# A change to a kernel

A Trainium2 kernel in Tile for eight cores. Each change is traced through the code before it is run; then its result is given, and at the end why.

## The inputs

From the reference program:

~~~python
kernel_name = 'mk_adj_preln_d2_adj_512_702b9b'
_drawn_inputs = setup_float32
def setup_float32(seed: int = 0):
    np.random.seed(seed)
    _w = jnp.asarray
    def _rec_inputs():
        import jax
        import jax.numpy as jnp
        _gk = jax.random.key(0)
        x = -0.0002928 + 1 * jax.random.normal(jax.random.fold_in(_gk, 1), (4096, 512), jnp.float32)
        _w = (1.0 + jnp.arange(4096, dtype=jnp.float32)) ** -0.5
        _w = _w / _w.mean()
        _pij = jnp.clip(0.00195312 * _w[:, None] * _w[None, :], 0.0, 1.0)
        _a = jax.random.uniform(jax.random.fold_in(_gk, 2), (4096, 4096)) < _pij
        _af = _a.astype(jnp.float32)
        adj = _af
        return x, adj
    x, adj = _rec_inputs()
    def _L0_gnn_setup():
        import jax, jax.numpy as jnp
        import numpy as np
        N = 8192
        D_IN = 512
        D_OUT = 512
        NEG_BIG = -9000000000000000.0
        key = jax.random.key(0)
        kx, ka, kw, kb, kn, ke = jax.random.split(key, 6)
        x = jax.random.normal(kx, (N, D_IN), dtype=jnp.float32)
        adj = (jax.random.uniform(ka, (N, N)) > 0.9).astype(jnp.float32)
        stdv = 1.0 / np.sqrt(D_OUT)
        weight = jax.random.uniform(kw, (D_IN, D_OUT), minval=-stdv, maxval=stdv, dtype=jnp.float32)
        bias = jax.random.uniform(kb, (D_OUT,), minval=-stdv, maxval=stdv, dtype=jnp.float32)
        node_w = jax.random.uniform(kn, (D_IN, 1), minval=-1.0, maxval=1.0, dtype=jnp.float32)
        stdv_e = 1.0 / np.sqrt(D_IN)
        edge_w = jax.random.uniform(ke, (D_IN, D_IN), minval=-stdv_e, maxval=stdv_e, dtype=jnp.float32)
        return {'x': x, 'adj': adj, 'weight': weight, 'bias': bias, 'node_w': node_w, 'edge_w': edge_w}
    _L0_gnn_all = _L0_gnn_setup()
    _L0_gnn_in = {k: v for k, v in _L0_gnn_all.items() if k in ('weight', 'bias', 'node_w', 'edge_w', )}
    del _L0_gnn_all
    def _L1_gnn_setup():
        import jax, jax.numpy as jnp
        import numpy as np
        key = jax.random.key(0)
        k1, k2, k3 = jax.random.split(key, 3)
        N, D_in, D_out = (8192, 512, 512)
        features = jax.random.normal(k1, (N, D_in), dtype=jnp.float32)
        adj = jax.random.uniform(k2, (N, N), dtype=jnp.float32)
        limit = float(np.sqrt(6.0 / (D_in + D_out)))
        weight = jax.random.uniform(k3, (D_in, D_out), dtype=jnp.float32, minval=-limit, maxval=limit)
        return {'features': features, 'adj': adj, 'weight': weight}
    _L1_gnn_all = _L1_gnn_setup()
    _L1_gnn_in = {k: v for k, v in _L1_gnn_all.items() if k in ('weight', )}
    del _L1_gnn_all
    return {
        "x": x,
        "adj": adj,
        "L0_gnn_weight": _L0_gnn_in["weight"],
        "L0_gnn_bias": _L0_gnn_in["bias"],
        "L0_gnn_node_w": _L0_gnn_in["node_w"],
        "L0_gnn_edge_w": _L0_gnn_in["edge_w"],
        "L1_gnn_weight": _L1_gnn_in["weight"],
    }
def setup_float32(seed=0):
    import zlib
    import numpy as np
    out = dict(_drawn_inputs(seed))
    spreads = {}
    factors = {'L0_gnn_weight': 29.767, 'L0_gnn_node_w': 28.863, 'L0_gnn_edge_w': 35.327}
    for name, (base, spread) in spreads.items():
        noise = np.random.default_rng([zlib.crc32(name.encode()), seed]).standard_normal(out[name].shape)
        drawn = base * np.exp(spread * noise) if base else spread * noise
        out[name] = jnp.asarray(drawn.astype(out[name].dtype))
    for name, factor in factors.items():
        out[name] = (out[name] * factor).astype(out[name].dtype)
    return out
def setup_inputs():
    return {k: jnp.asarray(v).astype(jnp.bfloat16) for k, v in setup_float32(0).items()}
~~~

## The kernel

This version passes the check below.

~~~python
import concourse.bass as bass
from concourse import mybir
BF = mybir.dt.bfloat16
F32 = mybir.dt.float32
ALU = mybir.AluOpType
ACT = mybir.ActivationFunctionType
AX = mybir.AxisListType
ALL = [list(range(8))]
def input_shard_spec():
    cores = ("core_a", "core_b", "hbm")
    return {"x": (cores, None), "adj": (cores, None)}
def kernel(tc, ins, outs):
    nc = tc.nc
    x, adj, out = ins["x"], ins["adj"], outs[0]
    w0, b0 = ins["L0_gnn_weight"], ins["L0_gnn_bias"]
    nw, ew, w1 = ins["L0_gnn_node_w"], ins["L0_gnn_edge_w"], ins["L1_gnn_weight"]
    from contextlib import ExitStack
    with ExitStack() as ctx:
        big = ctx.enter_context(tc.sbuf_pool(name="big", bufs=1))
        wk = ctx.enter_context(tc.sbuf_pool(name="wk", bufs=1))
        ps = ctx.enter_context(tc.psum_pool(name="ps", bufs=1))
        g1 = [big.tile([128, 8, 512], BF, name=f"g1_{t}") for t in range(4)]
        g2 = [big.tile([128, 8, 512], BF, name=f"g2_{t}") for t in range(4)]
        lg_all = big.tile([128, 8, 4], F32, name="lg_all")
        adjT = [big.tile([128, 16, 128], F32, name=f"adjT{t}") for t in range(4)]
        adjn = [big.tile([128, 4096], BF, name=f"adjn{t}") for t in range(4)]
        xs = big.tile([128, 2, 2, 512], BF, name="xs")
        x1s = [big.tile([128, 512], F32, name=f"x1_{t}") for t in range(4)]
        hhT = [big.tile([128, 4, 128], BF, name=f"hhT{t}") for t in range(4)]
        nwb = big.tile([128, 512], BF, name="nwb")
        bb = big.tile([128, 512], BF, name="bb")
        idf = big.tile([128, 128], F32, name="idf")
        ones = big.tile([128, 128], F32, name="ones")
        lg = big.tile([128, 4], F32, name="lg")
        lgm = big.tile([128, 1], F32, name="lgm")
        att = big.tile([128, 4], F32, name="att")
        eps = big.tile([128, 1], F32, name="eps")
        nc.vector.memset(eps[:], 1e-5)
        small = big.tile([128, 64], F32, name="small")
        def wload(w, nm):
            t = wk.tile([128, 2, 2, 512], BF, name=nm, tag="w", bufs=2)
            return t, nc.sync.dma_start(out=t[:], in_=w.rearrange("(kb p e) n -> p kb e n", p=128, e=2))
        nc.sync.dma_start(out=xs[:], in_=x.rearrange("(b p e) f -> p b e f", p=128, e=2))
        ewt, _ = wload(ew, "ewt")
        w0t, _ = wload(w0, "w0t")
        nc.scalar.dma_start(out=nwb[:], in_=nw[:, :].rearrange("k o -> (o k)").unsqueeze(0).to_broadcast([128, 512]))
        nc.scalar.dma_start(out=bb[:], in_=b0[:].unsqueeze(0).to_broadcast([128, 512]))
        adjr = adj.rearrange("(b p e) j -> b e p j", p=128, e=2)
        for t in range(4):
            nc.sync.dma_start(out=adjn[t][:], in_=adjr[t // 2, t % 2])
        nc.gpsimd.memset(ones[:], 1.0)
        nc.gpsimd.memset(idf[:], 0.0)
        nc.gpsimd.affine_select(out=idf[:], in_=idf[:], compare_op=ALU.not_equal, fill=1.0, base=0,
                                pattern=[[-1, 128]], channel_multiplier=1)
        def layernorm_stats(src, tag):
            st = wk.tile([128, 6], F32, name="st", tag="st", bufs=3)
            mv = wk.tile([128, 2], F32, name="mv", tag="mv", bufs=6)
            rs = wk.tile([128, 2], F32, name="rs", tag="rs", bufs=6)
            nc.vector.bn_stats(st[:], src)
            nc.vector.bn_aggr(mv[:], st[:])
            nc.scalar.activation(rs[:, 0:1], mv[:, 1:2], ACT.Ln, bias=eps[:], scale=1.0)
            nc.scalar.activation(rs[:, 0:1], rs[:, 0:1], ACT.Exp, scale=-0.5)
            nc.vector.scalar_tensor_tensor(rs[:, 1:2], mv[:, 0:1], -1.0, rs[:, 0:1], ALU.mult, ALU.mult)
            return rs
        def transpose_rows(h):
            pt = ps.tile([128, 2, 128], F32, name="pt", tag="tr", bufs=2)
            for kb in range(2):
                nc.tensor.transpose(pt[:, kb], h[:].bitcast(F32)[:, kb * 128:(kb + 1) * 128], idf[:])
            hT = wk.tile([128, 2, 128], F32, name="hT", tag="hT", bufs=4)
            nc.vector.tensor_copy(hT[:], pt[:])
            return hT[:].bitcast(BF).rearrange("p kb (i e) -> p kb i e", e=2)
        def adj_transposes(t):
            for q in range(4):
                pt = ps.tile([128, 4, 128], F32, name="pt", tag="tr", bufs=2)
                for s in range(4):
                    B = q * 4 + s
                    nc.tensor.transpose(pt[:, s], adjn[t][:].bitcast(F32)[:, B * 128:(B + 1) * 128], idf[:])
                if q % 2:
                    nc.scalar.activation(adjT[t][:, q * 4:q * 4 + 4], pt[:], ACT.Copy)
                else:
                    nc.vector.tensor_copy(adjT[t][:, q * 4:q * 4 + 4], pt[:])
            nc.vector.tensor_scalar(adjn[t][:], adjn[t][:], 0.0, -9e15, ALU.is_le, ALU.mult)
        def pairs(ap):
            return ap.bitcast(BF).rearrange("p B (i e) -> p B i e", e=2)
        cc = tc.collective(replica_groups=ALL, shared_outs=[g[:] for g in g1 + g2] + [lg_all[:]], sems=9)
        c = cc.__enter__()
        s1 = c.sems
        def send(c, dst, src, sem):
            inc = c.remote_dma_broadcast_einops(dst[:], src, remote_sem=sem, repeat="R p f -> S p R f")
            c.wait_inc(sem, inc, acquire=[dst[:]])
        hTs, hrs = [], []
        for t in range(4):
            xt = xs[:, t // 2, t % 2]
            rs = layernorm_stats(xt, t)
            hrs.append(rs)
            h = wk.tile([128, 512], BF, name="h", tag="h", bufs=2)
            nc.scalar.activation(h[:], xt, ACT.Relu, bias=rs[:, 1:2], scale=rs[:, 0:1])
            hT = transpose_rows(h)
            hTs.append(hT)
            pm = ps.tile([128, 4, 128], F32, name="pm", tag="s", bufs=3)
            for kc in range(4):
                for k in range(4):
                    nc.tensor.matmul(pm[:, kc], ewt[:, k // 2, k % 2, kc * 128:(kc + 1) * 128],
                                     hT[:, k // 2, :, k % 2], start=(k == 0), stop=(k == 3))
            nc.scalar.activation(hhT[t][:], pm[:], ACT.Copy)
            send(c, g1[t], hhT[t][:].rearrange("p a b -> p (a b)"), s1[t])
        for t in range(4):
            pm = ps.tile([128, 512], F32, name="pm", tag="s", bufs=3)
            for k in range(4):
                nc.tensor.matmul(pm[:], hTs[t][:, k // 2, :, k % 2], w0t[:, k // 2, k % 2],
                                 start=(k == 0), stop=(k == 3))
            sp = wk.tile([128, 512], BF, name="sp", tag="sp", bufs=4)
            nc.scalar.activation(sp[:], pm[:], ACT.Copy)
            send(c, g2[t], sp[:], s1[4 + t])
        for t in range(4):
            xt = xs[:, t // 2, t % 2]
            hf = wk.tile([128, 512], F32, name="hf", tag="hf", bufs=1)
            nc.scalar.activation(hf[:], xt, ACT.Relu, bias=hrs[t][:, 1:2], scale=hrs[t][:, 0:1])
            nc.vector.tensor_tensor_reduce(hf[:], hf[:], nwb[:], 1.0, 0.0, ALU.mult, ALU.add, lg[:, t:t + 1])
        send(c, lg_all, lg[:], s1[8])
        cc.__exit__(None, None, None)
        w1t, _ = wload(w1, "w1t")
        adj_transposes(0)
        adj_transposes(1)
        masked = {}
        cmax = {}
        def scores(t, pieces=(0, 1, 2, 3)):
            if t not in masked:
                masked[t] = {}
                cmax[t] = wk.tile([128, 8], F32, name="cmax", tag="cmax", bufs=2)
            negv = adjn[t][:].rearrange("p (c b j e) -> p b e c j", b=2, e=2, c=8)
            for pc in pieces:
                for hf in range(2):
                    pm = ps.tile([128, 4, 128], F32, name="pm", tag="s", bufs=3)
                    for k in range(4):
                        nc.tensor.matmul(
                            pm[:], hhT[t][:, k],
                            g1[pc][:].rearrange("p c (k j) -> p k c j", k=4)[:, k, hf * 4:hf * 4 + 4],
                            start=(k == 0), stop=(k == 3))
                    mk = wk.tile([128, 4, 128], F32, name="mk", tag="mk", bufs=14)
                    nc.vector.tensor_tensor_reduce(
                        mk[:], pm[:], negv[:, pc // 2, pc % 2, hf * 4:hf * 4 + 4], 1.0, -3.0e38,
                        ALU.add, ALU.max, cmax[t][:, hf * 4 + pc:hf * 4 + pc + 1])
                    masked[t][(pc, hf)] = mk
        rsum = {}
        def softmax(t):
            nmx = wk.tile([128, 1], F32, name="nmx", tag="nmx", bufs=2)
            nc.vector.tensor_reduce(nmx[:], cmax[t][:], AX.X, ALU.max, negate=True)
            sums = wk.tile([128, 8], F32, name="sums", tag="sums", bufs=2)
            pv = adjn[t][:].rearrange("p (c b j e) -> p b e c j", b=2, e=2, c=8)
            for hf in range(2):
                for pc in range(4):
                    nc.scalar.activation(pv[:, pc // 2, pc % 2, hf * 4:hf * 4 + 4], masked[t][(pc, hf)][:],
                                         ACT.Exp, bias=nmx[:], scale=1.0,
                                         accum_out=sums[:, hf * 4 + pc:hf * 4 + pc + 1])
            rsum[t] = sums
        def attend(t):
            acc = ps.tile([128, 512], F32, name="acc", tag="acc", bufs=3)
            for q in range(4):
                pt = ps.tile([128, 4, 128], F32, name="pt", tag="tr", bufs=2)
                for s in range(4):
                    B = q * 4 + s
                    nc.tensor.transpose(pt[:, s], adjn[t][:].bitcast(F32)[:, B * 128:(B + 1) * 128], idf[:])
                PT = wk.tile([128, 4, 128], F32, name="PT", tag="PT", bufs=4)
                nc.vector.tensor_tensor(PT[:].bitcast(BF), pt[:].bitcast(BF),
                                        adjT[t][:, q * 4:q * 4 + 4].bitcast(BF), ALU.mult)
                PTv = pairs(PT[:])
                for s in range(4):
                    B = q * 4 + s
                    for e in range(2):
                        nc.tensor.matmul(acc[:], PTv[:, s, :, e], g2[(B % 2) * 2 + e][:, B // 2],
                                         start=(B == 0 and e == 0), stop=(B == 15 and e == 1))
            return acc
        def node_softmax():
            mx = small
            nc.vector.tensor_reduce(lgm[:], lg_all[:].rearrange("p a b -> p (a b)"), AX.X, ALU.max)
            p1 = ps.tile([128, 512], F32, name="p1", tag="tr", bufs=2)
            nc.tensor.transpose(p1[0:1, 0:128], lgm[:], idf[:])
            nc.vector.tensor_reduce(mx[0:1, 0:1], p1[0:1, 0:128], AX.X, ALU.max, negate=True)
            p2 = ps.tile([128, 512], F32, name="p2", tag="tr", bufs=2)
            nc.tensor.matmul(p2[:, 0:1], ones[0:1, :], mx[0:1, 0:1], start=True, stop=True)
            nc.vector.tensor_copy(mx[:, 1:2], p2[:, 0:1])
            nc.scalar.activation(mx[:, 16:48], lg_all[:].rearrange("p a b -> p (a b)"), ACT.Exp,
                                 bias=mx[:, 1:2], scale=1.0, accum_out=mx[:, 2:3])
            p3 = ps.tile([128, 512], F32, name="p3", tag="tr", bufs=2)
            nc.tensor.matmul(p3[:, 0:1], ones[:], mx[:, 2:3], start=True, stop=True)
            nc.vector.reciprocal(mx[:, 3:4], p3[:, 0:1])
            nc.scalar.activation(mx[:, 8:12], lg[:], ACT.Exp, bias=mx[:, 1:2], scale=1.0)
            nc.vector.tensor_scalar(att[:], mx[:, 8:12], mx[:, 3:4], None, ALU.mult)
        def finish0(t, acc, c, sem):
            sc = wk.tile([128, 2], F32, name="sc", tag="sc", bufs=2)
            nc.vector.tensor_reduce(sc[:, 0:1], rsum[t][:], AX.X, ALU.add)
            nc.vector.reciprocal(sc[:, 1:2], sc[:, 0:1])
            nc.vector.tensor_tensor(sc[:, 0:1], sc[:, 1:2], att[:, t:t + 1], ALU.mult)
            xb = wk.tile([128, 512], F32, name="xb", tag="xb", bufs=1)
            nc.gpsimd.tensor_tensor(xb[:], xs[:, t // 2, t % 2], bb[:], ALU.add)
            nc.vector.scalar_tensor_tensor(x1s[t][:], acc[:], sc[:, 0:1], xb[:], ALU.mult, ALU.add)
            rs = layernorm_stats(x1s[t][:], t)
            h2 = wk.tile([128, 512], BF, name="h2", tag="h", bufs=2)
            nc.scalar.activation(h2[:], x1s[t][:], ACT.Relu, bias=rs[:, 1:2], scale=rs[:, 0:1])
            hT = transpose_rows(h2)
            pm = ps.tile([128, 512], F32, name="pm", tag="s", bufs=3)
            for k in range(4):
                nc.tensor.matmul(pm[:], hT[:, k // 2, :, k % 2], w1t[:, k // 2, k % 2],
                                 start=(k == 0), stop=(k == 3))
            hw = wk.tile([128, 512], BF, name="hw", tag="sp", bufs=4)
            nc.scalar.activation(hw[:], pm[:], ACT.Copy)
            send(c, g1[t], hw[:], sem)
        for pc in range(4):
            scores(0, (pc,))
        softmax(0)
        scores(1)
        softmax(1)
        adj_transposes(2)
        node_softmax()
        a0 = attend(0)
        scores(2)
        softmax(2)
        adj_transposes(3)
        a1 = attend(1)
        scores(3)
        softmax(3)
        cc = tc.collective(replica_groups=ALL, shared_outs=[g[:] for g in g1], sems=4)
        c = cc.__enter__()
        finish0(0, a0, c, c.sems[0])
        finish0(1, a1, c, c.sems[1])
        a2 = attend(2)
        finish0(2, a2, c, c.sems[2])
        a3 = attend(3)
        finish0(3, a3, c, c.sems[3])
        cc.__exit__(None, None, None)
        accs = {}
        def layer1(t, pieces, first, last):
            if first:
                accs[t] = ps.tile([128, 512], F32, name="acc", tag="acc", bufs=3)
            aT = pairs(adjT[t][:])
            todo = [(pc, cr) for pc in pieces for cr in range(8)]
            for i, (pc, cr) in enumerate(todo):
                nc.tensor.matmul(accs[t][:], aT[:, cr * 2 + pc // 2, :, pc % 2], g1[pc][:, cr],
                                 start=(first and i == 0), stop=(last and i == len(todo) - 1))
        cc = tc.collective(replica_groups=ALL, shared_outs=[g[:] for g in g2], sems=4)
        c = cc.__enter__()
        outr = out.rearrange("(c b p e) f -> b e p c f", p=128, e=2, c=8)
        def finish1(t):
            o = wk.tile([128, 512], BF, name="o", tag="sp", bufs=4)
            nc.vector.scalar_tensor_tensor(o[:], accs[t][:], 0.0, x1s[t][:], ALU.max, ALU.add)
            send(c, g2[t], o[:], c.sems[t])
            nc.sync.dma_start(out=outr[t // 2, t % 2], in_=g2[t][:])
        layer1(0, (0, 1, 2), True, False)
        layer1(1, (0, 1, 2), True, False)
        layer1(0, (3,), False, True)
        finish1(0)
        layer1(1, (3,), False, True)
        finish1(1)
        layer1(2, (0, 1, 2, 3), True, True)
        finish1(2)
        layer1(3, (0, 1, 2, 3), True, True)
        finish1(3)
        cc.__exit__(None, None, None)
~~~

## The check

Each version is built for the chip and then run in the instruction-level simulator with its race detector on. The run must end, and the outputs must be finite and agree with the reference within bounds. A version can fail by a data race, a semaphore race, a deadlock, NaN or inf, wrong values, a read of memory that it has not written, or a refusal by the build. The simulator fills memory that was never written with NaN and refuses most reads of bytes that still belong to an earlier tile. Tile gives a tile its slot at its first write; tiles of one tag take their slots in the order in which the code first writes them, while other ready work may be reordered; a deadlock over slots is found when the kernel is built. The race detector takes semaphore waits and drains, with what follows from them, as order. Queue order serves between TensorE's matmuls and transposes, except in the row-tile case below; on another engine it does not order a compute instruction's write after an earlier compute instruction's read, whatever the distance. It also counts as data races, when nothing orders them, two engines on one PSUM bank and 32-partition quadrant, reads included; two matmuls from different row tiles of one tiling mode into one bank and quadrant; and two Pool instructions in which different Q7 cores both read or both write the same 16 partitions, the cores being counted from each operand's start partition. A wait on an engine's compute instruction covers its earlier compute instructions. Most reads of SBUF or PSUM bytes last written under another tensor's name are refused, padding included.

## Change 1, to the kernel above

~~~diff
--- before.py
+++ after.py
@@ -2,6 +2,8 @@
 from concourse import mybir
 BF = mybir.dt.bfloat16
 F32 = mybir.dt.float32
+I32 = mybir.dt.int32
+PE = mybir.EngineType.PE
 ALU = mybir.AluOpType
 ACT = mybir.ActivationFunctionType
 AX = mybir.AxisListType
@@ -19,6 +21,7 @@
         big = ctx.enter_context(tc.sbuf_pool(name="big", bufs=1))
         wk = ctx.enter_context(tc.sbuf_pool(name="wk", bufs=1))
         ps = ctx.enter_context(tc.psum_pool(name="ps", bufs=1))
+        ctx.enter_context(tc.manual_schedule(engines={PE}))
         g1 = [big.tile([128, 8, 512], BF, name=f"g1_{t}") for t in range(4)]
         g2 = [big.tile([128, 8, 512], BF, name=f"g2_{t}") for t in range(4)]
         lg_all = big.tile([128, 8, 4], F32, name="lg_all")
@@ -34,34 +37,53 @@
         lg = big.tile([128, 4], F32, name="lg")
         lgm = big.tile([128, 1], F32, name="lgm")
         att = big.tile([128, 4], F32, name="att")
-        eps = big.tile([128, 1], F32, name="eps")
-        nc.vector.memset(eps[:], 1e-5)
         small = big.tile([128, 64], F32, name="small")
         def wload(w, nm):
             t = wk.tile([128, 2, 2, 512], BF, name=nm, tag="w", bufs=2)
-            return t, nc.sync.dma_start(out=t[:], in_=w.rearrange("(kb p e) n -> p kb e n", p=128, e=2))
-        nc.sync.dma_start(out=xs[:], in_=x.rearrange("(b p e) f -> p b e f", p=128, e=2))
-        ewt, _ = wload(ew, "ewt")
-        w0t, _ = wload(w0, "w0t")
-        nc.scalar.dma_start(out=nwb[:], in_=nw[:, :].rearrange("k o -> (o k)").unsqueeze(0).to_broadcast([128, 512]))
-        nc.scalar.dma_start(out=bb[:], in_=b0[:].unsqueeze(0).to_broadcast([128, 512]))
+            nc.sync.dma_start(out=t[:], in_=w.rearrange("(kb p e) n -> p kb e n", p=128, e=2))
+            return t
+        def after(load, *insts):
+            for i in insts:
+                tc.add_manual_dep(load.ins, i.ins.name, mybir.DependencyInfo(
+                    mybir.DependencyClass.Sync, mybir.DependencyReason.DATA), reason="DMA order")
         adjr = adj.rearrange("(b p e) j -> b e p j", p=128, e=2)
-        for t in range(4):
-            nc.sync.dma_start(out=adjn[t][:], in_=adjr[t // 2, t % 2])
+        def adj_load(t, *insts):
+            after(nc.sync.dma_start(out=adjn[t][:], in_=adjr[t // 2, t % 2]), *insts)
+        xr = x.rearrange("(b p e) f -> b e p f", p=128, e=2)
+        for t in range(4):
+            nc.sync.dma_start(out=xs[:, t // 2, t % 2], in_=xr[t // 2, t % 2])
+        ewt = wload(ew, "ewt")
+        adj_load(0)
+        w0t = wload(w0, "w0t")
         nc.gpsimd.memset(ones[:], 1.0)
         nc.gpsimd.memset(idf[:], 0.0)
         nc.gpsimd.affine_select(out=idf[:], in_=idf[:], compare_op=ALU.not_equal, fill=1.0, base=0,
                                 pattern=[[-1, 128]], channel_multiplier=1)
-        def layernorm_stats(src, tag):
-            st = wk.tile([128, 6], F32, name="st", tag="st", bufs=3)
-            mv = wk.tile([128, 2], F32, name="mv", tag="mv", bufs=6)
-            rs = wk.tile([128, 2], F32, name="rs", tag="rs", bufs=6)
-            nc.vector.bn_stats(st[:], src)
-            nc.vector.bn_aggr(mv[:], st[:])
-            nc.scalar.activation(rs[:, 0:1], mv[:, 1:2], ACT.Ln, bias=eps[:], scale=1.0)
-            nc.scalar.activation(rs[:, 0:1], rs[:, 0:1], ACT.Exp, scale=-0.5)
-            nc.vector.scalar_tensor_tensor(rs[:, 1:2], mv[:, 0:1], -1.0, rs[:, 0:1], ALU.mult, ALU.mult)
-            return rs
+        def rsqrt(y, v, n):
+            tmp = wk.tile([128, 4], F32, name="tmp", tag="tmp", bufs=6)
+            nc.vector.tensor_scalar(tmp[:, 0:n].bitcast(I32), v.bitcast(I32), 1, None, ALU.logical_shift_right)
+            nc.vector.tensor_scalar(y.bitcast(I32), tmp[:, 0:n].bitcast(I32), -1.0, float(0x5F3759DF), ALU.mult, ALU.add)
+            for _ in range(3):
+                if n == 1:
+                    nc.vector.scalar_tensor_tensor(tmp[:, 0:1], y, v, y, ALU.mult, ALU.mult)
+                else:
+                    nc.vector.tensor_tensor(tmp[:, 0:n], y, y, ALU.mult)
+                    nc.vector.tensor_tensor(tmp[:, 0:n], tmp[:, 0:n], v, ALU.mult)
+                nc.vector.tensor_scalar(tmp[:, 0:n], tmp[:, 0:n], -0.5, 1.5, ALU.mult, ALU.add)
+                nc.vector.tensor_tensor(y, y, tmp[:, 0:n], ALU.mult)
+        def layernorm_stats(srcs):
+            n = len(srcs)
+            mv = wk.tile([128, n, 2], F32, name="mv", tag=f"mv{n}", bufs=2)
+            rs = wk.tile([128, 2, n], F32, name="rs", tag=f"rs{n}", bufs=4)
+            ve = wk.tile([128, n], F32, name="ve", tag=f"ve{n}", bufs=2)
+            for i, src in enumerate(srcs):
+                st = wk.tile([128, 6], F32, name="st", tag="st", bufs=4)
+                nc.vector.bn_stats(st[:], src)
+                nc.vector.bn_aggr(mv[:, i], st[:])
+            nc.vector.tensor_scalar(ve[:], mv[:, :, 1], 1e-5, None, ALU.add)
+            rsqrt(rs[:, 0], ve[:], n)
+            nc.vector.scalar_tensor_tensor(rs[:, 1], mv[:, :, 0], -1.0, rs[:, 0], ALU.mult, ALU.mult)
+            return [(rs[:, 0, i:i + 1], rs[:, 1, i:i + 1]) for i in range(n)]
         def transpose_rows(h):
             pt = ps.tile([128, 2, 128], F32, name="pt", tag="tr", bufs=2)
             for kb in range(2):
@@ -88,13 +110,14 @@
         def send(c, dst, src, sem):
             inc = c.remote_dma_broadcast_einops(dst[:], src, remote_sem=sem, repeat="R p f -> S p R f")
             c.wait_inc(sem, inc, acquire=[dst[:]])
-        hTs, hrs = [], []
-        for t in range(4):
-            xt = xs[:, t // 2, t % 2]
-            rs = layernorm_stats(xt, t)
-            hrs.append(rs)
-            h = wk.tile([128, 512], BF, name="h", tag="h", bufs=2)
-            nc.scalar.activation(h[:], xt, ACT.Relu, bias=rs[:, 1:2], scale=rs[:, 0:1])
+        xt = [xs[:, t // 2, t % 2] for t in range(4)]
+        hTs, ev = [], []
+        hrs = layernorm_stats(xt[:1])
+        for t in range(4):
+            if t == 1:
+                hrs += layernorm_stats(xt[1:])
+            h = wk.tile([128, 512], BF, name="h", tag="h", bufs=3)
+            nc.scalar.activation(h[:], xt[t], ACT.Relu, bias=hrs[t][1], scale=hrs[t][0])
             hT = transpose_rows(h)
             hTs.append(hT)
             pm = ps.tile([128, 4, 128], F32, name="pm", tag="s", bufs=3)
@@ -102,26 +125,22 @@
                 for k in range(4):
                     nc.tensor.matmul(pm[:, kc], ewt[:, k // 2, k % 2, kc * 128:(kc + 1) * 128],
                                      hT[:, k // 2, :, k % 2], start=(k == 0), stop=(k == 3))
-            nc.scalar.activation(hhT[t][:], pm[:], ACT.Copy)
+            ev.append(nc.scalar.activation(hhT[t][:], pm[:], ACT.Copy))
             send(c, g1[t], hhT[t][:].rearrange("p a b -> p (a b)"), s1[t])
-        for t in range(4):
+        adj_load(1, ev[1])
+        adj_load(2, ev[3])
+        nc.sync.dma_start(out=nwb[:], in_=nw[:, :].rearrange("k o -> (o k)").unsqueeze(0).to_broadcast([128, 512]))
+        nc.sync.dma_start(out=bb[:], in_=b0[:].unsqueeze(0).to_broadcast([128, 512]))
+        adj_transposes(0)
+        sev = []
+        def support(t):
             pm = ps.tile([128, 512], F32, name="pm", tag="s", bufs=3)
             for k in range(4):
                 nc.tensor.matmul(pm[:], hTs[t][:, k // 2, :, k % 2], w0t[:, k // 2, k % 2],
                                  start=(k == 0), stop=(k == 3))
             sp = wk.tile([128, 512], BF, name="sp", tag="sp", bufs=4)
-            nc.scalar.activation(sp[:], pm[:], ACT.Copy)
+            sev.append(nc.scalar.activation(sp[:], pm[:], ACT.Copy))
             send(c, g2[t], sp[:], s1[4 + t])
-        for t in range(4):
-            xt = xs[:, t // 2, t % 2]
-            hf = wk.tile([128, 512], F32, name="hf", tag="hf", bufs=1)
-            nc.scalar.activation(hf[:], xt, ACT.Relu, bias=hrs[t][:, 1:2], scale=hrs[t][:, 0:1])
-            nc.vector.tensor_tensor_reduce(hf[:], hf[:], nwb[:], 1.0, 0.0, ALU.mult, ALU.add, lg[:, t:t + 1])
-        send(c, lg_all, lg[:], s1[8])
-        cc.__exit__(None, None, None)
-        w1t, _ = wload(w1, "w1t")
-        adj_transposes(0)
-        adj_transposes(1)
         masked = {}
         cmax = {}
         def scores(t, pieces=(0, 1, 2, 3)):
@@ -195,9 +214,9 @@
             xb = wk.tile([128, 512], F32, name="xb", tag="xb", bufs=1)
             nc.gpsimd.tensor_tensor(xb[:], xs[:, t // 2, t % 2], bb[:], ALU.add)
             nc.vector.scalar_tensor_tensor(x1s[t][:], acc[:], sc[:, 0:1], xb[:], ALU.mult, ALU.add)
-            rs = layernorm_stats(x1s[t][:], t)
+            (rs,) = layernorm_stats([x1s[t][:]])
             h2 = wk.tile([128, 512], BF, name="h2", tag="h", bufs=2)
-            nc.scalar.activation(h2[:], x1s[t][:], ACT.Relu, bias=rs[:, 1:2], scale=rs[:, 0:1])
+            nc.scalar.activation(h2[:], x1s[t][:], ACT.Relu, bias=rs[1], scale=rs[0])
             hT = transpose_rows(h2)
             pm = ps.tile([128, 512], F32, name="pm", tag="s", bufs=3)
             for k in range(4):
@@ -206,29 +225,38 @@
             hw = wk.tile([128, 512], BF, name="hw", tag="sp", bufs=4)
             nc.scalar.activation(hw[:], pm[:], ACT.Copy)
             send(c, g1[t], hw[:], sem)
-        for pc in range(4):
-            scores(0, (pc,))
+        scores(0, (0,))
+        for t in range(4):
+            support(t)
+        adj_load(3, sev[3])
+        w1t = wload(w1, "w1t")
+        for t in range(4):
+            hf = wk.tile([128, 512], F32, name="hf", tag="hf", bufs=1)
+            nc.scalar.activation(hf[:], xt[t], ACT.Relu, bias=hrs[t][1], scale=hrs[t][0])
+            nc.vector.tensor_tensor_reduce(hf[:], hf[:], nwb[:], 1.0, 0.0, ALU.mult, ALU.add, lg[:, t:t + 1])
+        send(c, lg_all, lg[:], s1[8])
+        cc.__exit__(None, None, None)
+        scores(0, (1, 2, 3))
         softmax(0)
+        adj_transposes(1)
         scores(1)
         softmax(1)
         adj_transposes(2)
+        scores(2)
         node_softmax()
         a0 = attend(0)
-        scores(2)
         softmax(2)
         adj_transposes(3)
+        scores(3)
         a1 = attend(1)
-        scores(3)
         softmax(3)
         cc = tc.collective(replica_groups=ALL, shared_outs=[g[:] for g in g1], sems=4)
         c = cc.__enter__()
         finish0(0, a0, c, c.sems[0])
+        a2 = attend(2)
         finish0(1, a1, c, c.sems[1])
-        a2 = attend(2)
+        a3 = attend(3)
         finish0(2, a2, c, c.sems[2])
-        a3 = attend(3)
-        finish0(3, a3, c, c.sems[3])
-        cc.__exit__(None, None, None)
         accs = {}
         def layer1(t, pieces, first, last):
             if first:
@@ -238,19 +266,21 @@
             for i, (pc, cr) in enumerate(todo):
                 nc.tensor.matmul(accs[t][:], aT[:, cr * 2 + pc // 2, :, pc % 2], g1[pc][:, cr],
                                  start=(first and i == 0), stop=(last and i == len(todo) - 1))
-        cc = tc.collective(replica_groups=ALL, shared_outs=[g[:] for g in g2], sems=4)
-        c = cc.__enter__()
         outr = out.rearrange("(c b p e) f -> b e p c f", p=128, e=2, c=8)
         def finish1(t):
             o = wk.tile([128, 512], BF, name="o", tag="sp", bufs=4)
             nc.vector.scalar_tensor_tensor(o[:], accs[t][:], 0.0, x1s[t][:], ALU.max, ALU.add)
             send(c, g2[t], o[:], c.sems[t])
             nc.sync.dma_start(out=outr[t // 2, t % 2], in_=g2[t][:])
-        layer1(0, (0, 1, 2), True, False)
-        layer1(1, (0, 1, 2), True, False)
-        layer1(0, (3,), False, True)
+        layer1(0, (0, 1), True, False)
+        finish0(3, a3, c, c.sems[3])
+        cc.__exit__(None, None, None)
+        cc = tc.collective(replica_groups=ALL, shared_outs=[g[:] for g in g2], sems=4)
+        c = cc.__enter__()
+        layer1(1, (0, 1), True, False)
+        layer1(0, (2, 3), False, True)
         finish1(0)
-        layer1(1, (3,), False, True)
+        layer1(1, (2, 3), False, True)
         finish1(1)
         layer1(2, (0, 1, 2, 3), True, True)
         finish1(2)
~~~

### Trace

1. The hunks, in order.
 - `I32` and `PE` names, and `manual_schedule(engines={PE})`: TensorE keeps code order.
 - `eps` goes; `wload` returns only the tile; `after` and `adj_load` add Sync edges; x is loaded in four DMAs; `adjn[0]` is loaded early.
 - `rsqrt` with tag `tmp` (6); batched `layernorm_stats` with tags `mv{n}`, `rs{n}`, `ve{n}`, `st` (4).
 - First loop: `h` bufs 3, `ev` list, `hrs` from two calls.
 - Loads of `adjn[1]`, `adjn[2]`, `nwb` and `bb` move; `adj_transposes(0)` moves inside the first collective; `support(t)`.
 - `finish0` takes `(rs,)`; `h2` still says bufs 2 on tag `h`.
 - The main order changes: part of scores(0), the supports and the logits come before the first exit; attends and finishes interleave.
 - `layer1(0, (0, 1))` runs in the second collective, before `finish0(3)`; the third collective opens later.

2. Loads. `xr[t // 2, t % 2]` gives rows b·256 + 2p + e, and `xs[:, t // 2, t % 2]` is the slot that the single old DMA filled with those rows. For t=3, b=1 and e=1 on both sides. All four slots are written before `bn_stats` reads them. `bb` and `nwb` are written by sync DMAs before the logits and `finish0` read them. Values unchanged.

3. Is `rsqrt` legal and accurate? `ve` is written by `tensor_scalar(ve[:], mv[:, :, 1], 1e-5, ...)`. For v near 1 the bits are 0x3F800000; shifted by one, 0x1FC00000. The second op runs in fp32, as the Trainium skill says of integer operands on VectorE: exact only below 2^24. Values near 1.6e9 round by about 64 units, a relative error near 1e-5 in the guess. Three Newton steps, `tmp = y*v*y`, `-0.5*tmp + 1.5`, `y *= tmp`, take a 3% guess to fp32 rounding. The shift is a separate instruction from the arithmetic, with int32 views on both sides. Only `tmp[:, 0:n]` is written and read, under one tensor's name. No NaN: v is at least 1e-5.

4. Shapes for n=3: `mv[:, i]` is [128,2]; `mv[:, :, 0]`, `rs[:, 0]` and `ve[:]` are [128,3]. For n=1 the scalar `v` is [128,1]. The returned pairs are [128,1], scale then bias, and all three activations that use them index `[0]` as scale and `[1]` as bias. `hrs` has one entry at t=0 and four from t=1, before it is indexed there.

5. Do the statistics slots live long enough? `rs1`: `hrs[0]` holds slot 0 until the logits loop; `finish0` takes three fresh slots and then slot 0, free by then. `rs3` has one tile. `mv` and `ve` are read at once. `hT` has four slots for `hTs[0..3]`, read by `support` before `finish0` asks for a fifth. No wait points forward.

6. Space, in bytes per partition. big: g1, g2, adjT, adjn 131072; lg_all 128; xs 4096; x1s 8192; hhT 4096; nwb and bb 2048; idf and ones 1024; lg, lgm, att 96 after padding; small 256. Sum 151008. wk: w 8192; h at three buffers 3072; hT 4096; sp 4096; hf 2048; mk 28672; PT 8192; xb 2048; cmax, nmx, sums, sc 256; st 128; tmp 192; mv 128; rs 256; ve 128. Sum 61504. Total 212512, against about 212800. About 300 bytes remain, provided that nothing unseen takes more. PSUM: tr 2 + s 3 + acc 3 = 8 banks, unchanged.

7. Tag `h` is asked for with bufs 3 and then 2. Whether the builder takes the first, the larger or objects is not printed. With either 2 or 3 slots each `h` is read by its transposes before the next-but-one is needed, so no slot cycle follows.

8. TensorE is now in code order: does a slot need a later TensorE instruction? `mk`: scores(0) takes 8; softmax(0) precedes scores(1); softmax(1) precedes scores(2); softmax(2) precedes scores(3). At most 8 are held, of 14. `cmax` has two: the tile for t=2 follows softmax(0). `tr` tiles are all evacuated by copies, multiplies, reductions or a reciprocal that need no later matmul. `s` likewise.

9. `sums` has two slots, yet `rsum[0]` is read in `finish0(0)`, after softmax(2) has asked for a third. Does this lock? The reader is `tensor_reduce(sc[:, 0:1], rsum[t][:], ...)` on VectorE, which is not in the manual set. It needs only `rsum[0]` and an `sc` slot, of which there are two, so it is ready work that may run early; the same holds for t=1 before softmax(3). No TensorE instruction stands in that chain. It closes.

10. `acc`, three slots: a0 0, a1 1, a2 2; a3 takes 0 after `finish0(0)` has read a0, which is earlier in code. `accs[0]` takes 1 after `finish0(1)`; `accs[1]` takes 2 after `finish0(2)`; `accs[2]` takes 0 after `finish0(3)`; `accs[3]` takes 1 after `finish1(0)`. Every release precedes its request.

11. Split accumulation. `layer1(0, (0, 1))` starts at i=0 and does not stop; `finish0(3)` then transposes into a `tr` bank and starts a group in an `s` bank. The Trainium skill says that a starting matmul clears bits only in its own 2 KiB bank, so the sum in slot 1 survives. `layer1(0, (2, 3))` adds 16 products, the last stopping: 32 in all.

12. Remote data. `scores(0, (0,))` reads `g1[0]` inside the first collective, after `wait_inc(..., acquire=[dst[:]])` in its `send`. Each core's send of `g1[0]` needs none of those scores, so no ring of cores forms through them. `layer1(0, (0, 1))` reads `g1[0]` and `g1[1]` after the acquires in `finish0(0)` and `finish0(1)`, both earlier on TensorE. The second collective opens on `g1` after scores(3), its last old reader; the third opens on `g2` after attend(3).

13. Load edges. `adj_load(1, ev[1])`, `adj_load(2, ev[3])` and `adj_load(3, sev[3])` follow instructions already traced. `sev[3]` needs scores(0,(0,)), hence `adjn[0]` and `g1[0]`, neither behind that load in the sync queue. `w1t` takes the slot of `ewt`, whose last reader is the first loop. Whichever way the edge is read, no cycle arises.

14. Mask order: `adj_transposes(t)` overwrites `adjn[t]` with the mask after its transposes, and precedes scores(t) for t = 0, 1, 2, 3 in the new order. `node_softmax` follows the logits' acquire, and `att` is ready before `finish0(0)`.

15. Forecast: no fault follows from the printed lines. The riskiest new access is the TensorE read of `g1[0]` in `layer1(0, (0, 1))` while the collective is open, closed by the `acquire` in `send`. What remains are the roughly 300 spare bytes and the two buffer counts on tag `h`, either of which would be a build refusal. A pass is expected.

Verdict before the run: it passes the check (chance of passing: 70 in 100).

### Result

The version was refused by the build.

~~~text
AssertionError: In a pool, same tags must have the same bufs, align_bytes and offset, but bufs 2 != 3 or align_bytes 32 != 32 or offset None != None for h
~~~

## Trying a fix

Step 7 names the clash, and step 15 counts it as a possible refusal. In the message, 3 is the first loop's `h` tile and 2 is `h2` in `finish0`; alignment and offset agree. `h2` must also ask for three, which keeps the change's extra buffer. No other printed tag has two counts.

~~~diff
--- before.py
+++ after.py
@@ -216,5 +216,5 @@
             nc.vector.scalar_tensor_tensor(x1s[t][:], acc[:], sc[:, 0:1], xb[:], ALU.mult, ALU.add)
             (rs,) = layernorm_stats([x1s[t][:]])
-            h2 = wk.tile([128, 512], BF, name="h2", tag="h", bufs=2)
+            h2 = wk.tile([128, 512], BF, name="h2", tag="h", bufs=3)
             nc.scalar.activation(h2[:], x1s[t][:], ACT.Relu, bias=rs[1], scale=rs[0])
             hT = transpose_rows(h2)
~~~

Both requests on tag `h` then name three buffers of the same size, so the assertion holds. Step 6 already counted three, 3072 bytes, which leaves about 300 of about 212800. An allocation outside the printed code could exceed that. The refusal may also have hidden a slot deadlock under the fixed TensorE order, but steps 8 to 10 find every release reachable. A pass is more likely than not. Chance of passing: 82 in 100.

The patched version passed the check.

The pass confirms that the two counts on tag `h` were the only fault the check finds, and that the total in SBUF fits with three buffers; it does not single out the risky steps of the change, and the patched version was not run on a chip. The patch cures the fault for the check, adds no order and gives up nothing of the change. No other printed tag needs mending.

## Why change 1 failed

The build's rule, stated in its own message, is that requests for one tag in one pool must agree on the buffer count, the alignment and the offset, since they share one set of slots. Before the change both requests on tag `h` in `wk` said `bufs=2`, so they agreed. No schedule, value or semaphore enters into the refusal.

On a chip. The build refuses this version, so no program exists and nothing reaches a chip.

The trace in hindsight. Step 7 met the cause and let it go. It noted that tag `h` "is asked for with bufs 3 and then 2", said that whether the builder objects "is not printed", and then tested only for a slot cycle, which answered a different question. The diff had edited one member of a matched pair, while the other shared tags, `tr` 2, `s` 3, `acc` 3, `sp` 4 and `w` 2, agree with themselves. Step 15 named the two counts as a possible refusal, yet forecast a pass; its statement that "no fault follows from the printed lines" was false, since both counts are printed.

Step 6 counts three buffers for `h`, which the refused version did not consistently ask for; with the repair the 3072 bytes hold. Step 13 says that `sev[3]` needs `scores(0, (0,))`; this holds, since TensorE keeps code order and those scores precede the `support` matmuls. The refusal tested nothing of the traces of `rsqrt`, `acc` and the collectives; the patched version, which keeps those lines, passed.

To carry over. When a change adds a tile under a tag that other calls share in the same pool, or alters the `bufs`, alignment or offset of one, find every call with that tag, helper functions included, and check that all three agree, since the build asserts it.
